# A change to a kernel

A Trainium2 kernel in raw Bass for eight cores. Each change is traced through the code before it is run; then its result is given, and at the end why.

## The inputs

From the reference program:

~~~python
kernel_name = 'mk_xattn_ffn_d1_seqx_r4_6da7fd'
~~~

The reference program's inputs, by name, type and shape, before any split over the cores:

~~~text
x: float32 [16, 256, 512]
ctx_2048: float32 [16, 256, 512]
mask_Bx1x2048_fk1: float32 [16, 1, 512]
L0_xattn_Wq: float32 [256, 256]
L0_xattn_bq: float32 [256]
L0_xattn_Wk: float32 [256, 256]
L0_xattn_bk: float32 [256]
L0_xattn_Wv: float32 [256, 256]
L0_xattn_bv: float32 [256]
L0_ffn_lut: float32 [16]
L0_ffn_gate_idx: int32 [1376, 512]
L0_ffn_up_idx: int32 [1376, 512]
L0_ffn_down_idx: int32 [512, 1376]
~~~

## The kernel

This version passes the check below. Parts that the changes do not touch are left out, as marked.

~~~python
import math
from contextlib import ExitStack
import concourse.bass as bass
from concourse import mybir
ALU = mybir.AluOpType
ACT = mybir.ActivationFunctionType
X = mybir.AxisListType.X
F32 = mybir.dt.float32
F16 = mybir.dt.float16
BF16 = mybir.dt.bfloat16
F32R = mybir.dt.float32r
I32 = mybir.dt.int32
U32 = mybir.dt.uint32
U16 = mybir.dt.uint16
F8 = mybir.dt.float8e4
P = 128
CORES = 8
BATCHES, C, T = 16, 256, 512
B = BATCHES // CORES
H, D = 16, 16
INTER, LUT = 1376, 16
KT = T // P
IT = -(-INTER // P)
ILAST = INTER - (IT - 1) * P
GATE0, UP0, DOWN0 = 0, KT * INTER, 2 * KT * INTER
WCOLS = DOWN0 + IT * T
Q = 32
LQ = LUT // 4
GROUP = 512
GROUPS = -(-WCOLS // GROUP)
LOOKS = 2 * GROUPS
REPS = 2
WIDE = 2 * GROUP
IDXS = 3
FIRST_GROUPS = 6
NEG = 1.0e6
LN2 = math.log(2.0)
EPS = 1e-5
SLOTS = 3
QPART = (0, 0, 1)
KPART = (1, 0, 0)
SEL2, SEL1, MSEL = 8, 528, 1056
SEL_AT = {"q": (SEL2, SEL1 - 4), "k": (SEL2 - 2, SEL1)}
WARM = 32
EXTRA = 3
MASKS = 4
QMASK = (0, 0, 1, 1)
KMASK = (0, 1, 0, 1)
MAXROW = 4 * 14 + EXTRA
HIGH = 0xFFFFF000
NEAREST = 1.0 + 2.0 ** -12
DW = D + 1
GT = C
NG = B * C // GT
GTT = GT // P
GATHER = 16 * 5
STEPS = 16
PAIRS = 2
TURNS = PAIRS * STEPS
QTURNS = TURNS // 4
LEAD = 11
RINGS = 2
FIRST_STEPS = ((8,), (9,), (10, 11), (12, 13), (14, 15))
NEXT_JOBS = {4: "v", 7: "q", 9: "k", 19: "v", 23: "q", 25: "k"}
MAX_TURNS = (5, 13, 21, 29)
LOOK_TURN = [1 + n * (B * TURNS - 3) // (LOOKS - 1) for n in range(LOOKS)]
def first_entries():
    steps = [("step", 0, n) for n in range(QTURNS)]
    stacks = [(name, 0, s) for s in range(2) for name in ("ks", "qs")]
    return [("mask", 0, 0), ("k", 0, 0), ("q", 0, 0)] + stacks[0:2] + steps + [("max", 0, 0)] + stacks[2:4]
def entries_of(b, m):
    last = b == B - 1
    made = []
    if b == 0 and m < len(FIRST_STEPS):
        made += [("step", b, n) for n in FIRST_STEPS[m]]
    elif m + LEAD < TURNS:
        made.append(("step", b, m + LEAD))
    elif not last:
        made.append(("step", b + 1, m + LEAD - TURNS))
    if m in MAX_TURNS and not (last and m == MAX_TURNS[-1]):
        s = MAX_TURNS.index(m) + 1
        made.append(("max", b + s // 4, s % 4))
    if m in NEXT_JOBS and not last:
        made.append((NEXT_JOBS[m], b + 1, m // (TURNS // 2)))
    return made
FIRST = first_entries()
HELD = [("k", 0, 1), ("q", 0, 1), ("v", 0, 0), ("v", 0, 1)]
RING = FIRST + [e for b in range(B) for m in range(TURNS) for e in entries_of(b, m)]
PLACE = {e: i for i, e in enumerate(RING)}
BY_ACT = [e for e in RING if e[0] in ("ks", "qs")]
BY_DVE = [e for e in RING if e[0] not in ("ks", "qs")]
def looks_at(b, m):
    return [n for n in range(LOOKS) if LOOK_TURN[n] == b * TURNS + m]
def group_width(k):
    return min(GROUP, WCOLS - k * GROUP)
def hot_turn(k, t):
    return LOOK_TURN[2 * k - 3] + 1 + t if k > 1 else t
def spread_turn(j):
    return hot_turn(2 * j - 3, 1) + 1
def words_turn(k):
    return spread_turn(k // 2) - 2 + k % 2
def wait(eng, sem, value):
    if value > 0:
        eng.wait_ge(sem, value)
def settle(eng, sem):
    eng.sem_inc(sem, 1)
def batches(body):
    for b in range(B):
        body(b, b % 2, last=b == B - 1)
def build(nc, x, ctx, mask, wq, bq, wk, bk, wv, bv, lut, idx, out):
    xmid = nc.dram_tensor("xmid", [B, C, T], F32, kind="Internal").ap()
    mask_rows = nc.dram_tensor("mask_rows", [B, 2, 2 * D, T], F32, kind="Internal").ap()
    den_rows = nc.dram_tensor("den_rows", [2, H // 2, T], F32, kind="Internal").ap()
    with ExitStack() as keep:
        w = keep.enter_context(nc.sbuf_tensor("w", [P, 2, WCOLS], F16))
        scales = keep.enter_context(nc.sbuf_tensor("scales", [P, 4], F32))
        ident16 = keep.enter_context(nc.sbuf_tensor("ident16", [P, P], F16))
# ... lines 118 to 120 left out
def layer(nc, st, x, ctx, mask, wq, bq, wk, bk, wv, bv, lut, idx, xmid, mask_rows, den_rows,
          w, scales, ident16, out):
    def sb(name, shape, dt=F32):
        return st.enter_context(nc.sbuf_tensor(name, shape, dt))
    def sb_in(some, name, shape, dt=F32):
        return some.enter_context(nc.sbuf_tensor(name, shape, dt))
    def sem(name):
        return st.enter_context(nc.semaphore(name))
# ... lines 129 to 179 left out
    xg = sb("xg", [P, 2, GTT, T])
    xs = sb("xs", [P, 2, T])
    xh = sb("xh", [P, GTT, 2, T], F16)
    xt = sb("xt", [P, 2, 2, KT, GT], F16)
# ... lines 184 to 190 left out
    ht = sb("ht", [P, IT, 2, GT], F16)
    res = sb("res", [P, 2, T])
# ... lines 193 to 195 left out
    with ExitStack() as some:
        ps_s = some.enter_context(nc.psum_tensor("ps_s", [P, 2 * RINGS, 512], F32))
        ps_j = some.enter_context(nc.psum_tensor("ps_j", [P, 512], F32))
        ps_t = some.enter_context(nc.psum_tensor("ps_t", [P, 2, 512], F32))
        ps_o = some.enter_context(nc.psum_tensor("ps_o", [P, 512], F32))
    ps_x = st.enter_context(nc.psum_tensor("ps_x", [P, 2, 1024], F16))
    ps_g = st.enter_context(nc.psum_tensor("ps_g", [P, 2, 512], F32))
    ps_u = st.enter_context(nc.psum_tensor("ps_u", [P, 2, 512], F32))
    ps_d = st.enter_context(nc.psum_tensor("ps_d", [P, 2, 512], F32))
    settled = sem("settled")
# ... lines 206 to 211 left out
    ring_out = sem("ring_out")
# ... lines 213 to 217 left out
    look_out = sem("look_out")
# ... lines 219 to 248 left out
    exp_done = sem("exp_done")
# ... lines 250 to 266 left out
    fdv = sem("f_dv")
    xh_rdy = sem("f_xh_rdy")
    turned = sem("f_turned")
    xt_rdy = sem("f_xt_rdy")
    gate_done = sem("f_gate_done")
    up_done = sem("f_up_done")
    sil_rdy = sem("f_sil_rdy")
    h_rdy = sem("f_h_rdy")
    ht_rdy = sem("f_ht_rdy")
    down_done = sem("f_down_done")
    f_res_rdy = sem("f_res_rdy")
    f_stored = [sem("f_stored0"), sem("f_stored1")]
    def width(i):
        return P if i < IT - 1 else ILAST
    def group_rows(a, n):
        return a[n, :, :].rearrange("(t p) f -> p t f", p=P)
    NSTACK = 16 * 2 * SLOTS
    def by_dma(b, s):
        return b + 1 if s >= 2 else b
    def place_of(e):
        if e in HELD:
            return (ps_t[:, 0, :], ps_t[:, 1, :], ps_j[:], ps_o[:])[HELD.index(e)]
        at = 2 * (PLACE[e] % RINGS)
        return ps_s[:, at:at + 2, :] if e[0] in ("step", "ks", "qs") else ps_s[:, at, :]
    def filled(eng, e):
        if e in HELD:
            eng.wait_ge(hold_done, HELD.index(e) + 1)
        else:
            eng.wait_ge(ring_done, PLACE[e] + 1)
    def drained(eng, e):
        if e in HELD:
            eng.wait_ge(hold_out, HELD.index(e) + 1)
        elif e in BY_ACT:
            eng.wait_ge(ring_act, BY_ACT.index(e) + 1)
        else:
            eng.wait_ge(ring_out, BY_DVE.index(e) + 1)
    def parts_of(name, b, half):
        if (name, b, half) in HELD:
            return {"k": o_sb, "q": rows2}[name]
        return {"k": (k0, kp)[b], "q": (q0, qp)[b]}[name]
    def rows_of(name, b, half):
        return {"k": o_sb, "q": rows2}[name] if (name, b, half) in FIRST else parts_of(name, b, half)
    def spread_words(eng, j):
        n = min(WIDE, WCOLS - j * WIDE)
        eng.wait_ge(words_rdy, min(2 * j + 2, GROUPS))
        wait(eng, hot_rdy, 2 * (j - 1))
        settle(eng, settled)
        for a in range(4):
            eng.dma_start(spread[a:P:4, j % REPS, :, 0:n // 2].bitcast(U16), words[:, j % 2, 0:n]
                          ).then_inc(spread_in[j % REPS], 16)
    def spread_mask(eng, b, s):
        for side, dst in ((0, qs), (1, ks)):
            rows = mask_rows[bass.ds(b, 1), side, :, :].rearrange("o s t -> (o s) t")
            eng.dma_start(dst[EXTRA:P:4, s // 2, 2 * (s % 2):2 * (s % 2) + 2, :],
                          rows.unsqueeze(1).to_broadcast([2 * D, 2, T])).then_inc(mask_set[s], 16)
    def make_words(eng, k):
        j, at = k // 2, k % 2 * GROUP
        n = group_width(k)
        eng.wait_ge(idx_in[k % IDXS], 16 * (k // IDXS + 1))
        if j >= 2 and k % 2 == 0:
            eng.wait_ge(spread_in[j % REPS], 64 * (j // REPS))
        eng.activation(words[:, j % 2, at:at + n], idx_sb[:, k % IDXS, 0:n], ACT.Exp, scale=LN2).then_inc(words_rdy, 1)
    def cut_low(eng, e, cuts):
        low = parts_of(*e)[:, 1, :]
        eng.wait_ge(hi_rdy, cuts + 1)
        eng.tensor_tensor(low.bitcast(F32R) if e in FIRST else low, rows_of(*e)[:, 1, :], rows_of(*e)[:, 0, :],
                          ALU.subtract).then_inc(parts_rdy, 1)
    with nc.Block() as block:
        @block.sync
        def _(sp):
            def load_rows(b):
                sp.dma_start(xn[:], x[bass.ds(b, 1), :, :].rearrange("o (p t) f -> p (o t) f", p=P)
                             ).then_inc(rows_in, 16)
            def load_context(b, par):
                sp.dma_start(cm[:], ctx[bass.ds(b, 1), :, :].rearrange("o (p t) f -> p (o t) f", p=P)
                             ).then_inc(ctx_in, 16)
                sp.dma_start(mb[:, par, :], mask[bass.ds(b, 1), 0, :].to_broadcast([P, T])).then_inc(mb_in, 16)
            def stack(b, s, readers):
                half, g2 = s // 2, s % 2
                for which, name in enumerate("kq" if b == 0 else "qk"):
                    dst, parts = {"q": (qs, QPART), "k": (ks, KPART)}[name]
                    src = parts_of(name, b, half)
                    sp.wait_ge(parts_rdy, b * 4 + 2 * half + which + 1)
                    settle(sp, settled)
                    wait(sp, t_done, readers)
                    for slot in range(SLOTS):
                        sp.dma_start(dst[slot:P:4, half, 2 * g2:2 * g2 + 2, :],
                                     src[64 * g2:64 * g2 + 64, parts[slot], :]).then_inc(stack_in[s], 16)
            def gather(b, s):
                if 4 * b + s == 0:
                    return
                half, g2 = ((s - 1) % 4) // 2, (s - 1) % 2
                sp.wait_ge(o_rdy, b * 4 + s)
                settle(sp, settled)
                wait(sp, res_rdy, b * 2 + (-2, -1, -1, 0)[s])
                for i in range(4):
                    sp.dma_start(num[64 * g2 + 16 * i:64 * g2 + 16 * i + 16, half, :],
                                 o_sb[32 * i:32 * i + 16, g2, :]).then_inc(gathered[g2], 16)
                sp.dma_start(den[32 * g2:32 * g2 + 32, half, :], o_sb[D:P:32, g2, :]).then_inc(gathered[g2], 16)
            def max_rows(n, half, g2):
                drained(sp, ("max", n // 4, n % 4))
                for part in range(2):
                    sp.dma_start(qs[MAXROW + 4 * part:P:64, half, 2 * g2:2 * g2 + 2, :],
                                 mt[:, g2, part, :]).then_inc(max_in, 16)
            load_rows(0)
            load_context(0, 0)
            sp.wait_ge(mparts_rdy, 1)
            sp.wait_ge(blank_out, 16)
            for b in range(B):
                sp.dma_start(mask_rows[b, 1, :, :].rearrange("(h j) t -> h j t", j=D)[:, 14:16, :],
# ... lines 377 to 382 left out
            for j in range(REPS):
                spread_words(sp, j)
            max_rows(0, 0, 0)
            sp.wait_ge(hold_done, 2)
            load_rows(1)
            stack(0, 2, 0)
            sp.wait_ge(hold_done, len(HELD))
            load_context(1, 1)
            def load_group(n):
                sp.wait_ge(stored, (n + 1) * 32)
                settle(sp, settled)
                sp.dma_start(xg[:, n % 2, :, :], group_rows(xmid, n)).then_inc(x_sem[n % 2], 16)
            def body(b, par, last=False):
                for turn in range(TURNS):
                    if turn == 2 * (1 - b):
                        stack(b, 3, b * TURNS)
                    if turn in (2, 10, 18, 26):
                        gather(b, turn // QTURNS)
                    if turn in (6, 14, 22):
                        s = turn // QTURNS + 1
                        max_rows(b * 4 + s, s // 2, s % 2)
                    if turn == 12 and not last:
                        stack(b + 1, 0, b * TURNS + QTURNS)
                    if turn == 17 and not last:
                        stack(b + 1, 1, b * TURNS + 2 * QTURNS)
                    if turn == 24 and last:
                        load_group(0)
                    if turn == 28 and not last:
                        stack(b + 1, 2, b * TURNS + 3 * QTURNS)
                    if turn == 30 and not last:
                        max_rows(b * 4 + 4, 0, 0)
                    for j in range(REPS, -(-GROUPS // 2)):
                        if spread_turn(j) == b * TURNS + turn:
                            spread_words(sp, j)
            batches(body)
            gather(B, 0)
            for n in range(NG):
                if n + 1 < NG:
                    load_group(n + 1)
                for t in range(GTT):
                    sp.wait_ge(f_res_rdy, n * GTT + (t + 1))
                    settle(sp, settled)
                    sp.dma_start(out[n, t * P:(t + 1) * P, :], res[:, t, :]).then_inc(f_stored[t], 16)
            for q in f_stored:
                sp.wait_ge(q, 16 * NG)
        @block.gpsimd
        def _(pool):
            pool.memset(zero[:, 0, :], 0.0).then_inc(blank_rdy, 1)
            pool.wait_ge(ones_set, 1)
            for b in range(B):
                pool.dma_start(num[b:P:32, 0, :], mask[b, :, :].to_broadcast([4, T])).then_inc(mask_in, 16)
            pool.memset(ident[:], 0.0).then_inc(ident_rdy, 1)
            pool.wait_ge(ident_rdy, 1)
            pool.affine_select(out=ident[:], in_=ident[:], compare_op=ALU.not_equal, fill=1.0, base=0,
                               pattern=[[-1, P]], channel_multiplier=1).then_inc(ident_rdy, 1)
            pool.dma_start(mask_sq[:], mask.rearrange("b o (j p) -> (b o j) p", p=P)).then_inc(mask_sq_in, 16)
            pool.memset(sel, 0.0).then_inc(sel_rdy, 1)
            pool.wait_ge(sel_rdy, 1)
            pool.wait_ge(ident_rdy, 2)
            for base, slot in ((SEL2, 0), (SEL2, 1), (SEL1, 0)):
                pool.tensor_copy(sel[:, base:base + 4 * P].rearrange("p (x s c) -> p x s c", s=SLOTS + 1, c=2)[:, :, slot, :].bitcast(F32R),
                                 ident[:].rearrange("p (x c) -> p x c", c=2)).then_inc(sel_rdy, 1)
            slot3 = msel.rearrange("p o (h d s) -> p o h d s", h=2, s=SLOTS + 1)
            for side, rows, row in ((0, slice(0, 2), 0), (0, slice(2, 4), 32), (1, slice(0, 4, 2), 64),
                                    (1, slice(1, 4, 2), 96), (1, slice(14, 16), 2)):
                pool.tensor_copy(slot3[:, side, :, rows, SLOTS].bitcast(F32R),
                                 ident[:, row:row + 1].unsqueeze(2).to_broadcast([P, 2, 2])).then_inc(sel_rdy, 1)
            pool.memset(vt[:, :, :, :, :, D:DW], 1.0).then_inc(ones_rdy, 1)
            def inv_std(b):
                pool.wait_ge(var_rdy, b + 1)
                pool.tensor_tensor(rstd[:], ve[:], mhalf[:], ALU.pow).then_inc(rstd_rdy, 1)
            def load_indices(k):
                wait(pool, words_rdy, k - IDXS + 1)
                pool.dma_start(idx_sb[:, k % IDXS, 0:group_width(k)], idx[:, k * GROUP:k * GROUP + group_width(k)]
                               ).then_inc(idx_in[k % IDXS], 16)
            def indices_at(turn):
                for k in range(FIRST_GROUPS, GROUPS):
                    if words_turn(k) == turn and k + IDXS < GROUPS:
                        load_indices(k + IDXS)
            def mask_values(b, par, half):
                drained(pool, ("v", b, half))
                drained(pool, ("mask", 0, 0))
                pool.tensor_tensor(vt[:, par, half, :, :, 0:D], vt[:, par, half, :, :, 0:D],
                                   mcol[:, b, :].unsqueeze(2).unsqueeze(3).to_broadcast([P, 4, 8, D]), ALU.mult
                                   ).then_inc(v_rdy, 1)
# ... lines 468 to 480 left out
            def send_inverse(b, half):
# ... lines 482 to 484 left out
                pool.dma_start(den_rows[half, :, :].rearrange("h (c t) -> (h c) t", t=64),
                               rden[:, half, :]).then_inc(bounce, 16)
                wait(pool, stored, u * 16)
                if u == 0:
                    for s in (2, 3):
# ... lines 490 to 493 left out
            def spread_inverse(b, half):
                pool.wait_ge(bounce, (b * 2 + half + 1) * 16)
                settle(pool, settled)
                pool.dma_start(rb, den_rows[half, :, :].unsqueeze(1).to_broadcast([8, D, T])
                               ).then_inc(rb_in, 16)
            def store_rows(b, half):
                u = b * 2 + half
                pool.wait_ge(rb_in, (u + 1) * 32)
                for p2 in range(2):
                    pool.wait_ge(gathered[p2], (u + 1) * GATHER)
                pool.tensor_tensor(rb, num[:, half, :], rb, ALU.mult).then_inc(res_rdy, 1)
                pool.wait_ge(res_rdy, u + 1)
                pool.tensor_tensor(xr, xr, rb, ALU.add).then_inc(sum_rdy, 1)
                pool.wait_ge(sum_rdy, u + 1)
                settle(pool, settled)
                pool.dma_start(xmid[bass.ds(b, 1), half * P:(half + 1) * P, :].rearrange("o p f -> (o p) f"),
                               xr).then_inc(stored, 16)
            def f_inv_std(n):
                pool.wait_ge(f_var_rdy, n + 1)
                pool.tensor_tensor(rstd[:], ve[:], mhalf[:], ALU.pow).then_inc(f_rstd_rdy, 1)
            def load_tm(b, par):
                m8 = mask[bass.ds(b, 1), 0, :].rearrange("o (c t) -> o c t", t=64)
                pool.dma_start(tm[:, par, :], m8.to_broadcast([8, 8, 64])).then_inc(tm_in, 16)
            def body(b, par, last=False):
                for turn in range(TURNS):
                    if turn == 0:
                        load_tm(b, par)
                    if turn == 5 and not last:
                        inv_std(b + 1)
                    if turn % QTURNS == 0 and (b > 0 if turn == 0 else not last):
                        s = turn // QTURNS - 1
                        pool.wait_ge(t_done, b * TURNS + turn)
                        settle(pool, settled)
                        spread_mask(pool, b + 1 if turn > 0 else b, s % 4)
                    if b > 0 and turn in (10, 11, 13):
                        (send_inverse, spread_inverse, store_rows)[(10, 11, 13).index(turn)](b - 1, 1)
                    if not last and NEXT_JOBS.get(turn - 1) == "v":
                        mask_values(b + 1, 1 - par, turn // (TURNS // 2))
                    if not last and turn - 2 in NEXT_JOBS and NEXT_JOBS[turn - 2] in "qk":
                        which = "qk".index(NEXT_JOBS[turn - 2])
                        cut_low(pool, ("qk"[which], b + 1, turn // (TURNS // 2)), b * 4 + 4 + 2 * (turn // (TURNS // 2)) + which)
                    if turn in (26, 27, 29):
                        (send_inverse, spread_inverse, store_rows)[(26, 27, 29).index(turn)](b, 0)
                    if turn == 28 and last:
                        f_inv_std(0)
                    indices_at(b * TURNS + turn)
            batches(body)
            send_inverse(B - 1, 1)
            spread_inverse(B - 1, 1)
            store_rows(B - 1, 1)
            pool.wait_ge(stored, 16 * 2 * B)
            for n in range(1, NG):
                f_inv_std(n)
        @block.scalar
        def _(act):
            def raise_part(e):
                rows = rows_of(*e)
                drained(act, e)
                act.activation(rows[:, 0, :], rows[:, 1, :], ACT.Copy, scale=NEAREST).then_inc(raised, 1)
            def take_out(n, p2, before):
                act.wait_ge(pv_done, n * 4 + 4)
                if n == 0:
                    for s in (2, 3):
                        act.wait_ge(stack_in[s], NSTACK)
                wait(act, gathered[p2], before * GATHER)
                act.activation(o_sb[:, p2, :], ps_o[:], ACT.Copy).then_inc(o_rdy, 1)
            def load_weight(name, half):
                w_sb, of = {"q": (wq_sb, wq), "k": (wk_sb, wk)}[name]
                cols = slice(half * P, (half + 1) * P)
                act.dma_start(w_sb[:, :, cols], of[:, cols].rearrange("(p k) o -> p k o", p=P)
                              ).then_inc(weight_in[(name, half)], 16)
            def copy_high(e, cuts):
                act.wait_ge(hi_rdy, cuts + 1)
                act.activation(parts_of(*e)[:, 0, :].bitcast(F32R), rows_of(*e)[:, 0, :], ACT.Copy).then_inc(hi_out, 1)
            def take_stack(e):
                name, _, s = e
                filled(act, e)
                act.activation({"ks": ks, "qs": qs}[name][:, s // 2, 2 * (s % 2):2 * (s % 2) + 2, :].bitcast(F32R),
                               place_of(e), ACT.Copy).then_inc(ring_act, 1)
# ... lines 573 to 584 left out
            def body(b, par, last=False):
                for m in range(TURNS):
                    g, pp = m // PAIRS, m % PAIRS
                    s = g // 4
                    if m % QTURNS == 0 and not (b == 0 and s == 0):
                        take_out(b * 4 + (s - 1), (s - 1) % 2, b * 2 + (-1, 0, 0, 1)[s])
                    act.wait_ge(t_done, b * TURNS + (m + 1))
                    if pp == 0:
                        wait(act, pv_done, b * 16 + (g - 1))
                    act.activation(probs[:, g % 2, 2 * pp:2 * pp + 2, :], ps_t[:], ACT.Exp,
                                   scale=0.25).then_inc(exp_done, 1)
                    for n in looks_at(b, m):
                        act.wait_ge(look_done, n + 1)
                        k, part = n // 2, n % 2
                        act.activation(w[:, part, k * GROUP:k * GROUP + group_width(k)], ps_j[:, 0:group_width(k)],
                                       ACT.Copy).then_inc(look_out, 1)
                    if not last and m - 1 in NEXT_JOBS and NEXT_JOBS[m - 1] in "qk":
                        which = "qk".index(NEXT_JOBS[m - 1])
                        raise_part(("qk"[which], b + 1, m // (TURNS // 2)))
                    for k in range(FIRST_GROUPS, GROUPS):
                        if words_turn(k) == b * TURNS + m:
                            make_words(act, k)
# ... lines 607 to 620 left out
                take_stack(e)
            for k in range(4, FIRST_GROUPS):
                make_words(act, k)
            act.wait_ge(blank_out, 16)
            act.wait_ge(mrow_out, 16 * (2 * MASKS + B))
            batches(body)
            def take_turned(n, par):
                for t in range(GTT):
                    act.wait_ge(turned, n * GTT + (t + 1))
                    act.activation(xt[:, par, :, :, t * P:(t + 1) * P],
                                   ps_x[:, t % 2, :].rearrange("p (a k t) -> p a k t", a=2, k=KT),
                                   ACT.Copy).then_inc(xt_rdy, 1)
            take_turned(0, 0)
            take_out(4 * B - 1, 1, 2 * B - 1)
            def group(n, par, last=False):
                for i in range(IT):
                    w = width(i)
                    act.wait_ge(gate_done, n * IT + (i + 1))
                    wait(act, h_rdy, n * IT + (i - 1))
                    act.activation(sil[0:w, i % 2, :], ps_g[0:w, i % 2, 0:GT], ACT.Silu,
                                   scale=scales[0:w, 0:1]).then_inc(sil_rdy, 1)
                if not last:
                    take_turned(n + 1, 1 - par)
            for n in range(NG):
                group(n, n % 2, last=n == NG - 1)
        @block.vector
        def _(dve):
            links = [0]
            def link(ins):
                links[0] += 1
                ins.then_inc(dv, 1)
                dve.wait_ge(dv, links[0])
            dve.memset(num[:, 0, :], 1.0).then_inc(ones_set, 1)
            dve.memset(mhalf[:], -0.5).then_inc(half_rdy, 1)
            def norm_stats(b):
# ... lines 656 to 662 left out
                link(ins)
                dve.tensor_scalar(ve[:], mv[:, :, 1], EPS, None, ALU.add).then_inc(var_rdy, 1)
            def normalise(b):
                dve.wait_ge(rstd_rdy, b + 1)
                for t in range(2):
                    ins = dve.tensor_scalar(xn[:, t, :], xn[:, t, :], mv[:, t, 0:1], rstd[:, t:t + 1],
                                            ALU.subtract, ALU.mult)
                ins.then_inc(xn_rdy, 1)
            def full(e):
                filled(dve, e)
            def cut_high(e, cuts):
                dve.wait_ge(raised, cuts + 1)
                dve.tensor_scalar(rows_of(*e)[:, 0, :].bitcast(U32), rows_of(*e)[:, 0, :].bitcast(U32), HIGH, None,
                                  ALU.bitwise_and).then_inc(hi_rdy, 1)
            def take_rows(b, par, half, name):
# ... lines 678 to 686 left out
                dve.scalar_tensor_tensor(out=rows_of(*e)[:, 1, :], in0=place_of(e), scalar=bias, in1=mb[:, par, :],
                                         op0=ALU.add, op1=ALU.mult).then_inc(hold_out if e in HELD else ring_out, 1)
            def take_v(b, par, half):
                e = ("v", b, half)
                full(e)
                wait(dve, pv_done, (b - 1) * 16)
                dve.wait_ge(bv_in, 16)
                dve.tensor_tensor(vt[:, par, half, :, :, 0:D],
                                  place_of(e).rearrange("p (j h d) -> p j h d", j=4, d=D),
                                  bv_b[:, half * P:(half + 1) * P].rearrange("p (h d) -> p h d", d=D)
                                  .unsqueeze(1).to_broadcast([P, 4, 8, D]), ALU.add
                                  ).then_inc(hold_out if e in HELD else ring_out, 1)
            def take_max(b, s):
                rows = place_of(("max", b, s))[0:16, 0:P]
                full(("max", b, s))
                wait(dve, max_in, (b * 4 + s - 1) * 32)
                link(dve.tensor_scalar(mt[:, s % 2, 0, :].bitcast(U32), rows.bitcast(U32), 0x80000000, HIGH,
                                       ALU.bitwise_xor, ALU.bitwise_and))
                dve.scalar_tensor_tensor(out=mt[:, s % 2, 1, :], in0=rows, scalar=-1.0, in1=mt[:, s % 2, 0, :],
                                         op0=ALU.mult, op1=ALU.subtract).then_inc(ring_out, 1)
            def maxima(b, n):
                s, col = n // QTURNS, n % QTURNS
                full(("step", b, n))
                dve.tensor_reduce(mx[:, s % 2, col:16:8], place_of(("step", b, n)), X, ALU.max).then_inc(ring_out, 1)
            def hot(k, t):
                n = group_width(k) // 2
# ... lines 713 to 723 left out
            def masked_inverse(b, par, half):
                u = b * 2 + half
                for p2 in range(2):
                    dve.wait_ge(gathered[p2], (u + 1) * GATHER)
                dve.wait_ge(tm_in, (b + 1) * 16)
                link(dve.reciprocal(rden[:, half, :], den[:, half, :]))
                wait(dve, bounce, (u - 1) * 16)
                dve.tensor_tensor(rden[:, half, :], rden[:, half, :], tm[:, par, :], ALU.mult
                                  ).then_inc(rden_rdy, 1)
# ... lines 733 to 748 left out
            def table_parts():
                link(dve.reciprocal(lt[:, 3:4], lt[:, 2:3]))
                link(dve.tensor_scalar(lt[:, 4:5], lt[:, 3:4], 2.0 ** 8, None, ALU.mult))
                link(dve.tensor_scalar(lut_q[:, 0, :], lut_q[:, 0, :], lt[:, 4:5], None, ALU.mult))
                link(dve.tensor_copy(lut16[:], lut_q[:, 0, :]))
                link(dve.tensor_copy(lut_q[:, 1, :], lut16[:]))
                link(dve.tensor_tensor(lut_q[:, 2, :], lut_q[:, 0, :], lut16[:], ALU.subtract))
            def table_unscale():
                link(dve.tensor_scalar(scales[:, 0:1], lt[:, 2:3], 2.0 ** -19, None, ALU.mult))
                link(dve.tensor_scalar(scales[:, 1:2], lt[:, 3:4], 2.0 ** -24, None, ALU.mult))
                link(dve.tensor_scalar(lt[:, 5:6], lt[:, 2:3], lt[:, 2:3], None, ALU.mult))
                link(dve.tensor_scalar(lt[:, 6:7], lt[:, 5:6], lt[:, 2:3], None, ALU.mult))
                link(dve.tensor_scalar(scales[:, 2:3], lt[:, 6:7], 2.0 ** -3, None, ALU.mult))
# ... lines 762 to 770 left out
            def table_diagonals():
                for part in range(2):
                    for t in range(LQ):
                        ins = dve.tensor_scalar(diag[:, part, t, :], eye[:], lut_q[:, 1 + part, t:t + 1],
                                                weight[:, 0:1], ALU.mult, ALU.mult)
                ins.then_inc(diag_rdy, 1)
# ... lines 777 to 792 left out
            dve.tensor_copy(mcol[:].rearrange("p b j -> p (b j)"), place_of(("mask", 0, 0))[:, 0:B * 4]
                            ).then_inc(ring_out, 1)
            normalise(0)
            table_unscale()
# ... lines 797 to 816 left out
            take_v(0, 0, 1)
            def f_norm(n, par):
                dve.wait_ge(x_sem[par], (n // 2 + 1) * 16)
                for t in range(GTT):
                    ins = dve.bn_stats(f_stats[:, t, :], xg[:, par, t, :])
                ins.then_inc(fdv, 1)
                dve.wait_ge(fdv, n * 2 + 1)
                settle(dve, settled)
                for t in range(GTT):
                    ins = dve.bn_aggr(f_mv[:, t, :], f_stats[:, t, :])
                ins.then_inc(fdv, 1)
                dve.wait_ge(fdv, n * 2 + 2)
                dve.tensor_scalar(ve[:], f_mv[:, :, 1], EPS, 2.0 ** -22, ALU.add, ALU.mult).then_inc(f_var_rdy, 1)
            def parts(n, par):
                dve.wait_ge(f_rstd_rdy, n + 1)
                wait(dve, turned, n * GTT)
                for t in range(GTT):
                    dve.tensor_scalar(xs[:, t % 2, :], xg[:, par, t, :], f_mv[:, t, 0:1], rstd[:, t:t + 1],
                                      ALU.subtract, ALU.mult).then_inc(xs_rdy, 1)
                    dve.wait_ge(xs_rdy, n * GTT + (t + 1))
                    dve.tensor_copy(xh[:, t, 0, :], xs[:, t % 2, :]).then_inc(xh_rdy, 1)
                    dve.wait_ge(xh_rdy, (n * GTT + t) * 2 + 1)
                    dve.tensor_tensor(xh[:, t, 1, :], xs[:, t % 2, :], xh[:, t, 0, :], ALU.subtract
                                      ).then_inc(xh_rdy, 1)
            def body(b, par, last=False):
                for m in range(TURNS):
                    for name, of, n in entries_of(b, m):
                        if name == "step":
                            maxima(of, n)
                        elif name == "max":
                            take_max(of, n)
                        elif name == "v":
                            take_v(of, 1 - par, n)
                        else:
                            take_rows(of, 1 - par, n, name)
                    if not last and m - 2 in NEXT_JOBS and NEXT_JOBS[m - 2] in "qk":
                        which = "qk".index(NEXT_JOBS[m - 2])
                        cut_high(("qk"[which], b + 1, m // (TURNS // 2)), 4 * b + 4 + 2 * (m // (TURNS // 2)) + which)
                    for k in range(1, GROUPS):
                        for t in range(2):
                            if hot_turn(k, t) == b * TURNS + m:
                                hot(k, t)
                    if m == 3 and not last:
                        norm_stats(b + 1)
                    if m == 6 and not last:
                        normalise(b + 1)
                    if m == 9 and b > 0:
                        masked_inverse(b - 1, 1 - par, 1)
                    if m == 25:
                        masked_inverse(b, par, 0)
                    if m == 27 and last:
                        f_norm(0, 0)
                    if m == 29 and last:
                        parts(0, 0)
            batches(body)
            masked_inverse(B - 1, 1, 1)
            def group(n, par, last=False):
                for i in range(IT):
                    w = width(i)
                    dve.wait_ge(sil_rdy, n * IT + (i + 1))
                    dve.wait_ge(up_done, n * IT + (i + 1))
                    if i == 0:
                        wait(dve, down_done, n * GTT)
                    dve.scalar_tensor_tensor(out=hf[0:w, i % 2, :], in0=sil[0:w, i % 2, :],
                                             scalar=scales[0:w, 1:2], in1=ps_u[0:w, i % 2, 0:GT],
                                             op0=ALU.mult, op1=ALU.mult).then_inc(h_rdy, 1)
                    dve.wait_ge(h_rdy, n * IT + (i + 1))
                    dve.tensor_copy(ht[0:w, i, 0, :], hf[0:w, i % 2, :]).then_inc(ht_rdy, 1)
                    dve.wait_ge(ht_rdy, (n * IT + i) * 2 + 1)
                    dve.tensor_tensor(ht[0:w, i, 1, :], hf[0:w, i % 2, :], ht[0:w, i, 0, :], ALU.subtract
                                      ).then_inc(ht_rdy, 1)
                if not last:
                    f_norm(n + 1, 1 - par)
                    parts(n + 1, 1 - par)
                for t in range(GTT):
                    dve.wait_ge(down_done, n * GTT + (t + 1))
                    wait(dve, f_stored[t % 2], n * 16)
                    dve.scalar_tensor_tensor(out=res[:, t % 2, :], in0=ps_d[:, t % 2, :],
                                             scalar=scales[:, 2:3], in1=xg[:, par, t, :],
                                             op0=ALU.mult, op1=ALU.add).then_inc(f_res_rdy, 1)
            for n in range(NG):
                group(n, n % 2, last=n == NG - 1)
        @block.tensor
        def _(pe):
            def project(name, b, half):
                ps = place_of((name, b, half))
                cols = slice(half * P, (half + 1) * P)
                pe.wait_ge(wv_in if name == "v" else weight_in[(name, half)], 16)
                if name == "q":
                    pe.wait_ge(xn_rdy, b + 1)
                else:
                    pe.wait_ge(ctx_in, 16 * (b + 1))
                if name == "v":
                    for j in range(4):
                        for t in range(2):
                            ins = pe.matmul(ps[:, j * P:(j + 1) * P], cm[:, t, j * P:(j + 1) * P],
                                            wv_sb[:, t, cols], start=t == 0, stop=t == 1)
                else:
                    w_sb, src = (wq_sb, xn) if name == "q" else (wk_sb, cm)
                    for t in range(2):
                        ins = pe.matmul(ps, w_sb[:, t, cols], src[:, t, :], start=t == 0, stop=t == 1)
                return ins
            def look_up(n):
                k, part = n // 2, n % 2
                wide = group_width(k)
                wait(pe, look_out, n)
                if n == 0:
                    drained(pe, ("v", 0, 0))
                pe.wait_ge(hot_rdy, k + 1)
                for e in range(LQ):
                    for g in range(4):
                        ones = onehot[:, k % 2, e % 2, g, 0:wide // 2].bitcast(F8)
                        ins = pe.matmul(ps_j[Q * g:Q * g + Q, 0:wide], diag[:, part, e, :],
                                        ones[:, e // 2:2 * wide:2], start=e == 0, stop=e == LQ - 1)
                ins.then_inc(look_done, 1)
            def pair_scores(ps, left, right, half, pair, at):
                for hp in range(2):
                    rows = slice(64 * hp, 64 * hp + 64)
                    ins = pe.matmul(ps[:, hp, :], left[rows, half, pair, at:at + P].bitcast(F32R),
                                    right[rows, half, pair, :].bitcast(F32R), start=True, stop=True)
                return ins
# ... lines 938 to 951 left out
            def fill(e):
# ... lines 953 to 975 left out
                ins.then_inc(ring_done, 1)
            def values(b, par, g):
                s, j = g // 4, g % 4
                half, h0 = s // 2, 4 * (s % 2)
                pe.wait_ge(exp_done, b * TURNS + PAIRS * (g + 1))
                if j == 0:
                    wait(pe, o_rdy, b * 4 + s)
                if g % 8 == 0:
                    pe.wait_ge(v_rdy, b * 2 + half + 1)
                if b == 0 and g == 0:
                    drained(pe, ("v", 0, 1))
                    pe.wait_ge(ones_rdy, 1)
                for i in range(4):
                    ins = pe.matmul(ps_o[32 * i:32 * i + DW, :], vt[:, par, half, j, h0 + i, :],
                                    probs[:, g % 2, i, :], start=(j == 0), stop=(j == 3))
                ins.then_inc(pv_done, 1)
            pe.wait_ge(blank_rdy, 1)
            zeros = zero[:, 0, :].bitcast(BF16)
            for _ in range(WARM):
                pe.matmul(ps_j[:], zeros[:, 0:P], zeros[:, 0:T], start=True, stop=True)
            for e in FIRST:
                fill(e)
                if e[0] == "step" and e[2] in (1, 3, 5):
                    held = HELD[e[2] // 2]
                    project(*held).then_inc(hold_done, 1)
            project(*HELD[3]).then_inc(hold_done, 1)
            pe.wait_ge(hold_out, 2)
            pe.wait_ge(diag_rdy, 1)
            def body(b, par, last=False):
                for m in range(TURNS):
                    g, pp = m // PAIRS, m % PAIRS
                    s, j = g // 4, g % 4
                    half, g2 = s // 2, s % 2
                    made = entries_of(b, m)
                    early = b == 0 and m < len(FIRST_STEPS)
                    if m % QTURNS == 0:
                        if not early:
                            for e in made:
                                fill(e)
                        if g > 0:
                            values(b, par, g - 1)
                        elif b > 0:
                            values(b - 1, 1 - par, STEPS - 1)
                        pe.wait_ge(max_in, (b * 4 + (s + 1)) * 32)
                    if m % QTURNS > 0 and not early:
                        for e in made:
                            fill(e)
                    wait(pe, exp_done, b * TURNS + m)
                    pair_scores(ps_t, ks, qs, half, 2 * g2 + pp, j * P).then_inc(t_done, 1)
                    if early:
                        for e in made:
                            fill(e)
                    for n in looks_at(b, m):
                        look_up(n)
                    if pp == 0 and j > 0:
                        values(b, par, g - 1)
            batches(body)
            def turn_rows(n, par):
                for t in range(GTT):
                    pe.wait_ge(xh_rdy, (n * GTT + (t + 1)) * 2)
                    wait(pe, xt_rdy, n * GTT + (t - 1))
                    for part in range(2):
                        for k in range(KT):
                            c = (part * KT + k) * P
                            ins = pe.transpose(ps_x[:, t % 2, c:c + P], xh[:, t, part, k * P:(k + 1) * P],
                                               ident16[:])
                    ins.then_inc(turned, 1)
            pe.wait_ge(ring_out, len(BY_DVE))
            turn_rows(0, 0)
            values(B - 1, 1, STEPS - 1)
            pe.wait_ge(look_out, LOOKS)
            pe.wait_ge(exp_done, B * TURNS)
            def group(n, par, last=False):
                pe.wait_ge(xt_rdy, (n + 1) * GTT)
                for i in range(IT):
                    wide = width(i)
                    for base, ps, done, free in ((GATE0, ps_g, gate_done, sil_rdy), (UP0, ps_u, up_done, h_rdy)):
                        wait(pe, free, n * IT + (i - 1))
                        for k in range(KT):
                            c = base + k * INTER + i * P
                            for wp, part in ((0, 0), (0, 1), (1, 0)):
                                first, end = k == 0 and wp == 0 and part == 0, k == KT - 1 and wp == 1
                                ins = pe.matmul(ps[0:wide, i % 2, 0:GT], w[:, wp, c:c + wide], xt[:, par, part, k, :],
                                                start=first, stop=end)
                        ins.then_inc(done, 1)
                if n == 0:
                    pe.wait_ge(o_rdy, 4 * B)
                pe.wait_ge(ht_rdy, (n + 1) * (2 * IT))
                for t in range(GTT):
                    wait(pe, f_res_rdy, n * GTT + (t - 1))
                    for i in range(IT):
                        wide = width(i)
                        c = DOWN0 + i * T
                        for wp, part in ((0, 0), (1, 0), (0, 1)):
                            ins = pe.matmul(ps_d[:, t % 2, :], ht[0:wide, i, part, t * P:(t + 1) * P],
                                            w[0:wide, wp, c:c + T], start=(i == 0 and wp == 0 and part == 0),
                                            stop=(i == IT - 1 and part == 1))
                    ins.then_inc(down_done, 1)
                    if t == 0 and not last:
                        turn_rows(n + 1, 1 - par)
            for n in range(NG):
                group(n, n % 2, last=n == NG - 1)
def kernel(x, ctx_2048, mask_Bx1x2048_fk1, L0_xattn_Wq, L0_xattn_bq, L0_xattn_Wk, L0_xattn_bk, L0_xattn_Wv,
           L0_xattn_bv, L0_ffn_lut, L0_ffn_gate_idx, L0_ffn_up_idx, L0_ffn_down_idx):
    import numpy as np
    import concourse.bacc as bacc
    from concourse.bass_utils import run_bass_kernel_spmd
    c = np.ascontiguousarray
    a = lambda v: np.asarray(v)
    def tiles(i):
        t = a(i).T
        pad = -t.shape[0] % P
        t = np.pad(t, ((0, pad), (0, 0)))
        return t.reshape(-1, P, t.shape[1]).transpose(1, 0, 2).reshape(P, -1)
    def by_row(v):
        v = a(v)
        return v.reshape(4, 2, 2, D, -1).transpose(0, 2, 3, 1, 4).reshape(v.shape)
    idx = np.concatenate([tiles(L0_ffn_gate_idx), tiles(L0_ffn_up_idx), tiles(L0_ffn_down_idx)], axis=1)
    shared = {
        "wq": c(by_row(L0_xattn_Wq).T), "bq": c(by_row(L0_xattn_bq).reshape(2, P).T),
        "wk": c(by_row(L0_xattn_Wk).T), "bk": c(by_row(L0_xattn_bk).reshape(2, P).T),
        "wv": c(a(L0_xattn_Wv).T), "bv": c(a(L0_xattn_bv).reshape(1, C)),
        "lut": c(a(L0_ffn_lut).reshape(1, LUT)), "idx": c(idx.reshape(4, Q, WCOLS).transpose(1, 0, 2).reshape(P, WCOLS)),
    }
    split = {"x": a(x), "ctx": a(ctx_2048), "mask": a(mask_Bx1x2048_fk1)}
    maps = [{**{n: c(v[B * core:B * core + B]) for n, v in split.items()}, **shared} for core in range(CORES)]
    nc = bacc.Bacc("TRN2", target_bir_lowering=False, num_devices=CORES, dynamic_dma_scratch_size=8192)
    args = [nc.dram_tensor(n, v.shape, mybir.dt.from_np(v.dtype), kind="ExternalInput").ap()
            for n, v in maps[0].items()]
    out = nc.dram_tensor("out", [B, C, T], F32, kind="ExternalOutput").ap()
    build(nc, *args, out)
    r = run_bass_kernel_spmd(nc, maps, core_ids=list(range(CORES)))
    return np.concatenate([r.results[core]["out"] for core in range(CORES)], axis=0)
~~~

## The check

Each version is built for the chip and then run in the instruction-level simulator with its race detector on. The run must end, and the outputs must be finite and agree with the reference within bounds. A version can fail by a data race, a semaphore race, a deadlock, NaN or inf, wrong values, a read of memory that it has not written, or a refusal by the build. The simulator fills memory that was never written with NaN and refuses most reads of bytes that still belong to an earlier tile.

## Change 1, to the kernel above

~~~diff
--- before.py
+++ after.py
@@ -280,6 +280,8 @@
         return P if i < IT - 1 else ILAST
     def group_rows(a, n):
         return a[n, :, :].rearrange("(t p) f -> p t f", p=P)
+    def down_columns(n, t):
+        return [slice(0, T)] if (n, t) != (NG - 1, GTT - 1) else [slice(0, T // 2), slice(T // 2, T)]
     NSTACK = 16 * 2 * SLOTS
     def by_dma(b, s):
         return b + 1 if s >= 2 else b
@@ -405,7 +407,7 @@
                         stack(b + 1, 0, b * TURNS + QTURNS)
                     if turn == 17 and not last:
                         stack(b + 1, 1, b * TURNS + 2 * QTURNS)
-                    if turn == 24 and last:
+                    if turn == 18 and last:
                         load_group(0)
                     if turn == 28 and not last:
                         stack(b + 1, 2, b * TURNS + 3 * QTURNS)
@@ -420,11 +422,12 @@
                 if n + 1 < NG:
                     load_group(n + 1)
                 for t in range(GTT):
-                    sp.wait_ge(f_res_rdy, n * GTT + (t + 1))
-                    settle(sp, settled)
-                    sp.dma_start(out[n, t * P:(t + 1) * P, :], res[:, t, :]).then_inc(f_stored[t], 16)
-            for q in f_stored:
-                sp.wait_ge(q, 16 * NG)
+                    for c, cols in enumerate(down_columns(n, t)):
+                        sp.wait_ge(f_res_rdy, n * GTT + (t + 1) + c)
+                        settle(sp, settled)
+                        sp.dma_start(out[n, t * P:(t + 1) * P, cols], res[:, t, cols]).then_inc(f_stored[t], 16)
+            sp.wait_ge(f_stored[0], 16 * NG)
+            sp.wait_ge(f_stored[1], 16 * (NG + 1))
         @block.gpsimd
         def _(pool):
             pool.memset(zero[:, 0, :], 0.0).then_inc(blank_rdy, 1)
@@ -534,7 +537,7 @@
                         cut_low(pool, ("qk"[which], b + 1, turn // (TURNS // 2)), b * 4 + 4 + 2 * (turn // (TURNS // 2)) + which)
                     if turn in (26, 27, 29):
                         (send_inverse, spread_inverse, store_rows)[(26, 27, 29).index(turn)](b, 0)
-                    if turn == 28 and last:
+                    if turn == 24 and last:
                         f_inv_std(0)
                     indices_at(b * TURNS + turn)
             batches(body)
@@ -630,7 +633,6 @@
                     act.activation(xt[:, par, :, :, t * P:(t + 1) * P],
                                    ps_x[:, t % 2, :].rearrange("p (a k t) -> p a k t", a=2, k=KT),
                                    ACT.Copy).then_inc(xt_rdy, 1)
-            take_turned(0, 0)
             take_out(4 * B - 1, 1, 2 * B - 1)
             def group(n, par, last=False):
                 for i in range(IT):
@@ -838,6 +840,11 @@
                     dve.wait_ge(xh_rdy, (n * GTT + t) * 2 + 1)
                     dve.tensor_tensor(xh[:, t, 1, :], xs[:, t % 2, :], xh[:, t, 0, :], ALU.subtract
                                       ).then_inc(xh_rdy, 1)
+            def take_turned(n, par):
+                for t in range(GTT):
+                    dve.wait_ge(turned, n * GTT + (t + 1))
+                    dve.tensor_copy(xt[:, par, :, :, t * P:(t + 1) * P],
+                                    ps_x[:, t % 2, :].rearrange("p (a k t) -> p a k t", a=2, k=KT)).then_inc(xt_rdy, 1)
             def body(b, par, last=False):
                 for m in range(TURNS):
                     for name, of, n in entries_of(b, m):
@@ -864,10 +871,12 @@
                         masked_inverse(b - 1, 1 - par, 1)
                     if m == 25:
                         masked_inverse(b, par, 0)
+                    if m == 23 and last:
+                        f_norm(0, 0)
+                    if m == 24 and last:
+                        parts(0, 0)
                     if m == 27 and last:
-                        f_norm(0, 0)
-                    if m == 29 and last:
-                        parts(0, 0)
+                        take_turned(0, 0)
             batches(body)
             masked_inverse(B - 1, 1, 1)
             def group(n, par, last=False):
@@ -889,11 +898,12 @@
                     f_norm(n + 1, 1 - par)
                     parts(n + 1, 1 - par)
                 for t in range(GTT):
-                    dve.wait_ge(down_done, n * GTT + (t + 1))
                     wait(dve, f_stored[t % 2], n * 16)
-                    dve.scalar_tensor_tensor(out=res[:, t % 2, :], in0=ps_d[:, t % 2, :],
-                                             scalar=scales[:, 2:3], in1=xg[:, par, t, :],
-                                             op0=ALU.mult, op1=ALU.add).then_inc(f_res_rdy, 1)
+                    for c, cols in enumerate(down_columns(n, t)):
+                        dve.wait_ge(down_done, n * GTT + (t + 1) + c)
+                        dve.scalar_tensor_tensor(out=res[:, t % 2, cols], in0=ps_d[:, t % 2, cols],
+                                                 scalar=scales[:, 2:3], in1=xg[:, par, t, cols],
+                                                 op0=ALU.mult, op1=ALU.add).then_inc(f_res_rdy, 1)
             for n in range(NG):
                 group(n, n % 2, last=n == NG - 1)
         @block.tensor
@@ -1001,6 +1011,16 @@
             project(*HELD[3]).then_inc(hold_done, 1)
             pe.wait_ge(hold_out, 2)
             pe.wait_ge(diag_rdy, 1)
+            def turn_rows(n, par):
+                for t in range(GTT):
+                    pe.wait_ge(xh_rdy, (n * GTT + (t + 1)) * 2)
+                    wait(pe, xt_rdy, n * GTT + (t - 1))
+                    for part in range(2):
+                        for k in range(KT):
+                            c = (part * KT + k) * P
+                            ins = pe.transpose(ps_x[:, t % 2, c:c + P], xh[:, t, part, k * P:(k + 1) * P],
+                                               ident16[:])
+                    ins.then_inc(turned, 1)
             def body(b, par, last=False):
                 for m in range(TURNS):
                     g, pp = m // PAIRS, m % PAIRS
@@ -1029,22 +1049,10 @@
                         look_up(n)
                     if pp == 0 and j > 0:
                         values(b, par, g - 1)
+                    if m == 26 and last:
+                        pe.wait_ge(ring_out, len(BY_DVE))
+                        turn_rows(0, 0)
             batches(body)
-            def turn_rows(n, par):
-                for t in range(GTT):
-                    pe.wait_ge(xh_rdy, (n * GTT + (t + 1)) * 2)
-                    wait(pe, xt_rdy, n * GTT + (t - 1))
-                    for part in range(2):
-                        for k in range(KT):
-                            c = (part * KT + k) * P
-                            ins = pe.transpose(ps_x[:, t % 2, c:c + P], xh[:, t, part, k * P:(k + 1) * P],
-                                               ident16[:])
-                    ins.then_inc(turned, 1)
-            pe.wait_ge(ring_out, len(BY_DVE))
-            turn_rows(0, 0)
-            values(B - 1, 1, STEPS - 1)
-            pe.wait_ge(look_out, LOOKS)
-            pe.wait_ge(exp_done, B * TURNS)
             def group(n, par, last=False):
                 pe.wait_ge(xt_rdy, (n + 1) * GTT)
                 for i in range(IT):
@@ -1058,21 +1066,27 @@
                                 ins = pe.matmul(ps[0:wide, i % 2, 0:GT], w[:, wp, c:c + wide], xt[:, par, part, k, :],
                                                 start=first, stop=end)
                         ins.then_inc(done, 1)
+                        if n == 0 and i == 0 and base == GATE0:
+                            values(B - 1, 1, STEPS - 1)
+                            pe.wait_ge(exp_done, B * TURNS)
                 if n == 0:
                     pe.wait_ge(o_rdy, 4 * B)
-                pe.wait_ge(ht_rdy, (n + 1) * (2 * IT))
                 for t in range(GTT):
                     wait(pe, f_res_rdy, n * GTT + (t - 1))
-                    for i in range(IT):
-                        wide = width(i)
-                        c = DOWN0 + i * T
-                        for wp, part in ((0, 0), (1, 0), (0, 1)):
-                            ins = pe.matmul(ps_d[:, t % 2, :], ht[0:wide, i, part, t * P:(t + 1) * P],
-                                            w[0:wide, wp, c:c + T], start=(i == 0 and wp == 0 and part == 0),
-                                            stop=(i == IT - 1 and part == 1))
-                    ins.then_inc(down_done, 1)
+                    for cols in down_columns(n, t):
+                        for i in range(IT):
+                            wide = width(i)
+                            c = DOWN0 + i * T
+                            if t == 0:
+                                pe.wait_ge(ht_rdy, 2 * (n * IT + (i + 1)))
+                            for wp, part in ((0, 0), (1, 0), (0, 1)):
+                                ins = pe.matmul(ps_d[:, t % 2, cols], ht[0:wide, i, part, t * P:(t + 1) * P],
+                                                w[0:wide, wp, c + cols.start:c + cols.stop],
+                                                start=(i == 0 and wp == 0 and part == 0), stop=(i == IT - 1 and part == 1))
+                        ins.then_inc(down_done, 1)
                     if t == 0 and not last:
                         turn_rows(n + 1, 1 - par)
+            pe.wait_ge(look_out, LOOKS)
             for n in range(NG):
                 group(n, n % 2, last=n == NG - 1)
 def kernel(x, ctx_2048, mask_Bx1x2048_fk1, L0_xattn_Wq, L0_xattn_bq, L0_xattn_Wk, L0_xattn_bk, L0_xattn_Wv,
~~~

### Trace

1. Hunks in order.
- `down_columns(n, t)`: one slice 0:512, except (1, 1), which gives 0:256 and 256:512.
- SP: `load_group(0)` moves from turn 24 to 18 of the last batch (xg, x_sem, stored).
- SP store loop: waits `f_res_rdy` with `+ c` and stores by column slice. The final waits are 16·NG and 16·(NG+1).
- Pool: `f_inv_std(0)` moves from turn 28 to 24 (ve, rstd).
- ACT: the call `take_turned(0, 0)` goes. The function stays for group 1.
- DVE: it gains its own `take_turned`. f_norm moves to turn 23, parts to 24, and take_turned runs at 27 (xh, ps_x, xt, xt_rdy).
- DVE final loop: per-column `down_done` wait and write of res.
- PE: `turn_rows` is defined earlier and called at turn 26. The last `values` and the exp_done wait go inside group 0 after its first gate tile, and look_out is waited before the groups.
- PE down loop: per-column groups into ps_d, with ht_rdy waited per i at t = 0.

2. PSUM map. The first stack holds ps_s (banks 0-3), ps_j (4), ps_t (5-6) and ps_o (7), and is released. If allocation restarts at the same place, ps_x is banks 0-1, ps_g 2-3, ps_u 4-5 and ps_d 6-7. Whatever the base, `ps_d[:, t % 2, :]` is 512 fp32 = 2048 bytes, which is one bank.

3. Early load_group(0). It waits `stored` >= 32. Store u=0 is pool turn 29 of batch 0 and u=1 is pool turn 13 of batch 1, so 32 is reachable. Could the SP block hold up u=1? That store needs gathered = 160 on both semaphores. The last of those DMAs is `gather(1, 0)` at SP turn 2, well before 18. No cycle. Whether xg, xs, xh or xt share bytes with attention buffers lies in the omitted declarations (lines 129 to 179 and 184 to 190), so nothing is concluded from it.

4. Is there a cycle among DVE 23, pool 24, DVE 24? DVE `f_norm(0, 0)` waits x_sem[0] = 16 from SP turn 18, then raises f_var_rdy to 1. Pool turn 24 raises f_rstd_rdy to 1, and DVE turn 24 consumes it. Pool's turn 26 `send_inverse` comes later and follows DVE turn 25. DVE's turn 25 inverse with u=2 needs gathered 240. That comes from `gather(1, 1)` at turn 10 and `gather(1, 2)` at turn 18, the latter ahead of load_group in the same turn. The order is acyclic. The earlier user of ve and rstd, `normalise(1)`, is batch 0 turn 6 on the same DVE queue, and parts follow through the semaphores.

5. PE turn 26: `pe.wait_ge(ring_out, len(BY_DVE))`. Have all ring entries been filled by then? For the last batch, steps end at m = 20 (m + 11 < 32), and max entries are at 5, 13 and 21, since 29 is excluded. The last fill is m = 21 and its DVE drain is DVE turn 21, so the wait is satisfiable and the ring banks are free. xh_rdy 2 and 4 come from `parts(0, 0)` at DVE turn 24. The xt_rdy waits are -1 and 0, hence skipped. The look-ups of turn 26 need hot work of turns <= 26, which precedes DVE's block at 27. No deadlock.

6. DVE turn 27 waits turned 1, then 2. It reads ps_x bank 0 while PE may write ps_x bank 1: different banks. The read is fp16 from PSUM into SBUF, legal for VectorE. The output `xt[:, 0, :, :, t*P:...]` matches the view `p a k t`. Who raises xt_rdy? DVE gives 1 and 2, and ACT gives 3 and 4 for group 1. ACT's turned 3 exists only after PE passed xt_rdy >= 2 in group 0, so the increments are ordered around that wait. The waits 1 and 2 in `turn_rows(1, 1)` are already met.

7. The start of group 0. look_out = 66 is waited first, so w is complete and ps_j is idle. Gate i=0 writes ps_g[0], a drained ring bank. `values(1, 1, 15)` then waits exp_done 32 + 32 = 64 and adds into ps_o with start=False. The gate matmul's start flag clears a different bank, so the partial sums in ps_o survive. ACT's take_out waits pv_done 32, which this call raises, before its first silu. Up i=0 uses ps_u[0] (former ps_j). Up i=1 uses former ps_t after exp_done 64. ps_d waits o_rdy 8. All closed by printed waits.

8. Counts at the end. down_done: 1, 2, 3, then 4 and 5. f_res_rdy: 1, 2, 3, 4, 5. DVE waits `n * GTT + (t + 1) + c` = 4 and 5, and SP the same. f_stored[1] receives 16 + 16 + 16 = 48 = 16·(NG+1). Two DMAs may be in flight on it, but only the full total is waited. DVE's res reuse wait of 16 at n=1 precedes both. Counts close.

9. ht_rdy per i at t = 0: `2 * (n * IT + (i + 1))` covers both parts of tile i. At i=10, n=1 it is 44, everything. t=1 reads the same tiles. Overwrite of ht in group 1 waits down_done 2. Closed.

10. The split last tile, (n, t) = (1, 1). PE runs 33 matmuls into `ps_d[:, 1, 0:256]`, and the last raises down_done to 4. What stands between it and the first matmul into `ps_d[:, 1, 256:512]`? `wait(pe, f_res_rdy, n * GTT + (t - 1))` sits above the column loop, with value 2. The only wait inside is guarded by `if t == 0`. turn_rows is also t == 0 only. So there is none, and PE goes straight on.

11. The other side: DVE waits down_done 4 and issues `scalar_tensor_tensor(... in0=ps_d[:, 1, 0:256] ...)` on all 128 partitions. PE is then writing columns 256 to 511 of the same 2 KiB bank in the same four quadrants, 33 matmuls long. The DVE read waits only for increment 4. f_res_rdy 4 is awaited by SP, never by PE. Neither direction is ordered. Do the disjoint columns help? The Trainium skill, under PSUM, says a TensorE write and a VectorE read on one bank and quadrant at once collide, disjoint columns included, and asks for semaphores by bank. Nothing closes this.

12. Does the split also harm the values? The second half's start flag clears has_written bits for the bank but not data, and the first group is already complete. Sums would stay right, so the fault is the conflict rather than accumulation.

13. Weighing. The early FFN start holds in the printed lines. Aliasing of xt or xg remains unseen. The certain fault is the split of ps_d[1]: DVE reads the first half while PE fills the second half of that bank with no wait between. The overlap follows from program structure, since DVE is idle waiting for exactly that increment. The forecast is a data race of the PSUM bank kind, at the very last output tile.

Verdict before the run: it fails with a data race (chance of passing: 14 in 100).

### Result

The version failed with a data race.

~~~text
PsumBankConflict: PSUM bank conflict (core 0): DVE READ(ps_d) and the earlier PE WRITE(ps_d) both use PSUM bank 7, partitions 0-31, and nothing orders them: the earlier instruction is PE instruction #2265 and engine DVE is only synchronized with PE instructions through #2245.
Prior Instruction I-4570 :  PE Matmult out=[dt.float32@ps_d_set+768:[[1024, 128], [1, 256]]] in=[dt.float16@w_set+30976:[[33280, 128], [1, 256]], dt.float16@ht_set+3200:[[5632, 128], [1, 128]]] start_tensor_calc=False stop_tensor_calc=False tile_size=(128, 128) tile_position=(0, 0) 
Current Instruction I-1825 : DVE TensorScalarPtr wait:S[f_down_done]>=4 out=[dt.float32@res_set+512:[[1024, 128], [1, 256]]] in=[dt.float32@ps_d_set+512:[[1024, 128], [1, 256]], dt.float32@scales_set+2:[[4, 128], [1, 1]], dt.float32@xg_set+1536:[[2048, 128], [1, 256]]] op0=AluOpType.mult reverse0=False op1=AluOpType.add reverse1=False apply_transpose=False is_tensor_scalar_addr=False is_scalar_tensor_tensor=True is_tensor_tensor_scan=False negate_second_output=False  update:S[f_res_rdy]++1
~~~

## Trying a fix

Steps 10 and 11 found this: DVE's read at ps_d_set+512, after f_down_done 4, meets PE #2265 writing ps_d_set+768 in bank 7. A repair must separate the halves by bank; ps_d[:, 0] is free once f_res_rdy reaches 3, so both halves can still overlap.

~~~diff
--- before.py
+++ after.py
@@ -902,5 +902,5 @@
                     for c, cols in enumerate(down_columns(n, t)):
                         dve.wait_ge(down_done, n * GTT + (t + 1) + c)
-                        dve.scalar_tensor_tensor(out=res[:, t % 2, cols], in0=ps_d[:, t % 2, cols],
+                        dve.scalar_tensor_tensor(out=res[:, t % 2, cols], in0=ps_d[:, (t + c) % 2, cols],
                                                  scalar=scales[:, 2:3], in1=xg[:, par, t, cols],
                                                  op0=ALU.mult, op1=ALU.add).then_inc(f_res_rdy, 1)
@@ -1073,6 +1073,6 @@
                     pe.wait_ge(o_rdy, 4 * B)
                 for t in range(GTT):
-                    wait(pe, f_res_rdy, n * GTT + (t - 1))
-                    for cols in down_columns(n, t):
+                    for piece, cols in enumerate(down_columns(n, t)):
+                        wait(pe, f_res_rdy, n * GTT + (t - 1) + piece)
                         for i in range(IT):
                             wide = width(i)
@@ -1081,5 +1081,5 @@
                                 pe.wait_ge(ht_rdy, 2 * (n * IT + (i + 1)))
                             for wp, part in ((0, 0), (1, 0), (0, 1)):
-                                ins = pe.matmul(ps_d[:, t % 2, cols], ht[0:wide, i, part, t * P:(t + 1) * P],
+                                ins = pe.matmul(ps_d[:, (t + piece) % 2, cols], ht[0:wide, i, part, t * P:(t + 1) * P],
                                                 w[0:wide, wp, c + cols.start:c + cols.stop],
                                                 start=(i == 0 and wp == 0 and part == 0), stop=(i == IT - 1 and part == 1))
~~~

The second half now goes to ps_d[:, 0] after f_res_rdy 3, which follows the DVE read of tile (1, 0) there. DVE reads bank 7 for the first half while PE writes the other bank. The new wait needs only down_done 3 and the earlier store, so it makes no cycle, and all totals stay as they were. PSUM space does not grow. A fault later than the reported one could still show, but little code follows it. Chance of passing: 91 in 100.

The patched version passed the check.

The patched version passed, though it was not run on a chip. The run confirms that the two halves no longer conflict, and the patch cures the fault. "A repair must separate the halves by bank" is too strong: a PE wait for `f_res_rdy` 4 before the second half would also order them, without their overlap. The patch keeps that overlap and gives up only a start of the second half before `f_res_rdy` 3.

## Why change 1 failed

The deciding rule is in the PSUM skill page and the message: two engines on one bank and quadrant must be ordered, disjoint columns included. Before the change one `down_done` increment covered the whole tile, and `f_res_rdy` guarded reuse of each bank. By that page a chip is exposed too: overlapping accesses raise PSUM_COLLISION and can return wrong data. Not run on a chip.

The trace in hindsight. Steps 10 and 11 decided it, and both hold. The message's bank 7 for `ps_d[:, 1]` agrees with the map that step 2 made conditional.

Step 3 left open whether xg, xs, xh or xt share bytes with attention buffers, their neighbours being left out. The patched version keeps the early start, so the check finds no such conflict there. Step 4's account of `send_inverse` leans on a partly left-out body. Step 4 also calls `normalise(1)` the earlier user of ve, but the printed `normalise` reads rstd and mv, not ve. Pool's `inv_std(1)` reads ve, and the wait for `rstd_rdy` in `normalise(1)` puts that read before `f_norm(0, 0)`, so the order still holds.

To carry over. When an output tile in PSUM is split so that one half is read while TensorE computes the other, check that the halves lie in different banks or different 32-partition quadrants, or that a wait orders the read before the next write; disjoint columns of one bank are not enough.
